# A change to a kernel

A Trainium2 kernel in raw Bass. Each change is traced through the code before it is run; then its result is given, and at the end why.

## The inputs

From the reference program:

~~~python
kernel_name = 'mk_perceiver_d1_seqx_r4_77a807'
~~~

The reference program's inputs, by name, type and shape:

~~~text
x: float32 [64, 32, 256]
ctx_768: float32 [64, 257, 192]
mask_1x1xSxS2_bk0: bool [1, 1, 32, 257]
L0_xattn_ln_gamma: float32 [256]
L0_xattn_ln_beta: float32 [256]
L0_xattn_Wq: float32 [256, 1024]
L0_xattn_Wkv: float32 [192, 2048]
L0_xattn_Wo: float32 [1024, 256]
L0_xattn_bo: float32 [256]
L0_attn_ln_gamma: float32 [256]
L0_attn_ln_beta: float32 [256]
L0_attn_W_qkv: float32 [256, 768]
L0_attn_b_qkv: float32 [768]
L0_attn_W_proj: float32 [256, 256]
L0_attn_b_proj: float32 [256]
L0_ffn_W_r: float32 [256, 256]
L0_ffn_W_k: float32 [256, 256]
L0_ffn_W_v: float32 [256, 256]
L0_ffn_mu_r: float32 [256]
L0_ffn_mu_k: float32 [256]
~~~

## The kernel

This version passes the check below. Parts that the changes do not touch are left out, as marked.

~~~python
from contextlib import ExitStack
import concourse.bass as bass
from concourse import mybir
ALU = mybir.AluOpType
ACT = mybir.ActivationFunctionType
AX = mybir.AxisListType
F32 = mybir.dt.float32
F32R = mybir.dt.float32r
I32 = mybir.dt.int32
U8 = mybir.dt.uint8
P = 128
NB, NQ, DM = 64, 32, 256
NK, DC = 257, 192
NKF = 256
NH, DH = 16, 64
SH, SD = 16, 16
GB = 8
NG = NB // GB
TOK = GB * NQ
XT_TILES = TOK // P
HT = 4
NT = NH // HT
NPAIR = NH // 2
NCTX = 4
EPS = 1e-5
BIG = 3.0e38
MASKED = 1.0e30
EXP_MAX = -87.0
RSQRT_SEED = float(0x5F3759DF)
NEWTON = 3
QK = [job for p in range(0, NPAIR, 2) for job in (("main", p), ("main", p + 1), ("tail", p))]
STEPS = [
    "CT XB OT0 S0 A0 R1 N1 P0 OT1 S1 A1 S2 R0 OT2 P1 A2 N0 S3 OT3 A3 AC A4".split(),
    "CT WO0 S0 R1 N1 P0 S1 WO1 S2 R0 P1 B0 N0 S3 B1 AC B2".split(),
    "CT B3 B4 S0 R1 T2 N1 P0 XT S1 S2 R0 QT P1 N0 X1 Q0 S3 AC KT".split(),
    "CT KM0 S0 R1 VR N1 P0 KM1 S1 SC0 S2 E0 R0 Q1 P1 KM2 N0 S3 KM3 SC1 AC SM0 E1 W0".split(),
    "CT SM1 W1 S0 R1 Q2 N1 P0 S1 PT0 S2 R0 P1 PT1 N0 S3 AC PV".split(),
    "CT S0 R1 Q3 N1 P0 T4 S1 S2 R0 PJ P1 C0 N0 S3 C1 AC C2".split(),
    "CT C3 C4 T3 S0 R1 M0 N1 P0 M1 S1 S2 R0 FR P1 LV0 N0 EZ S3 FK KA AC".split(),
    "LV1 S0 R1 SG N1 P0 S1 FV YO S2 R0 P1 N0 S3 AC".split(),
    "R1 N1 K0 P0 K1 K2 P1 K3 K4 K5 AC K6 LT K7 CT K8 K9 K10 K11".split(),
]
FLOW = [name for step in STEPS for name in step]
AUX = ["CT0"]
for j, step in enumerate(STEPS[:GB]):
    AUX += [f"CT{j + 1}" if name == "CT" else name for name in step if name in ("CT", "LV0", "LV1")]
AUX.append("LT")
PRE = [name for name in FLOW if name in ("XT", "Q0", "Q1", "Q2", "Q3")]
POST = [name for name in FLOW if name in (
    "OT0", "OT1", "OT2", "OT3", "WO0", "WO1", "T2", "QT", "KT", "VR", "SC0", "SC1", "PT0", "PT1", "PV", "T4",
    "PJ", "T3", "FR", "FK", "FV")]
FOR_PRE = PRE + ["A0", "A1", "A2", "A3", "A4"] + [f"K{n}" for n in range(len(QK))]
CORE = ("CT", "S0", "S1", "S2", "S3", "R0", "R1", "N0", "N1", "P0", "P1", "AC", "LV0", "LV1", "LT")
ON_DVE = ("OT1", "OT3", "P0")
LN_LINKS = 5 + 3 * NEWTON
def perceiver_layer(nc, x, ctx_in, mask, g1, be1, Wq, Wkv, Wo, bo, g2, be2, Wqkv, bqkv, Wproj, bproj,
                    Wr, Wk, Wv, mur, muk, out):
    with ExitStack() as es:
        def sb(name, shape, dt=F32):
            return es.enter_context(nc.sbuf_tensor(name, shape, dt))
        def sem(name):
            return es.enter_context(nc.semaphore(name))
        def psum(name):
            return es.enter_context(nc.psum_tensor(name, [P, 512], F32))
        wq = sb("wq", [P, 2, NH * DH])
        nwk = sb("nwk", [P, NH, P])
        nwkt = sb("nwkt", [P, NPAIR, P])
        wvn = sb("wvn", [P, NH * DH])
        wvb = sb("wvb", [P, NPAIR, P])
        wo = sb("wo", [P, NPAIR, DM])
# ... lines 71 to 76 left out
        G1, B1, G2, B2, MUR, MUK, MUR1, MUK1 = range(8)
# ... lines 78 to 88 left out
        left_h = sb("left_h", [P, 2, NB], F32R)
        left_l = sb("left_l", [P, 2, NB], F32R)
        leftr = sb("leftr", [P, 2, 16, GB])
        cx_in = [sb(f"cx_in{r}", [P, 2, 256]) for r in range(NCTX)]
        cT_h = [sb(f"cT_h{r}", [P, 2, NK + 1], F32R) for r in range(2)]
        cT_l = [sb(f"cT_l{r}", [P, 2, NK + 1], F32R) for r in range(2)]
        qk_h = sb("qk_h", [P, GB, NH * NQ], F32R)
        qk_l = sb("qk_l", [P, GB, NH * NQ], F32R)
        qk_t = sb("qk_t", [P, GB, NH * NQ], F32R)
        sm = sb("sm", [P, 2, NK])
        nmx = sb("nmx", [P, 2, NT])
        ssum = sb("ssum", [P, 2, NT])
        rsum = sb("rsum", [P, 2, NT])
        pr = [sb(f"pr{r}", [P, NT, NK]) for r in range(2)]
        prT = sb("prT", [P, 2, NH * NQ])
        lastp = sb("lastp", [P, NT, GB])
        spread = sb("spread", [P, GB, NQ])
        lv = sb("lv", [P, NH, DH])
        acm = sb("acm", [P, NH, TOK])
        act_ = sb("act_", [P, NPAIR, TOK])
        xn = sb("xn", [P, 2, DM])
        xnT = sb("xnT", [P, 2, TOK])
        qT = sb("qT", [P, NPAIR, TOK])
        xb = sb("xb", [P, 2, DM])
        x1 = sb("x1", [P, 2, DM])
        x2 = x1
        hn = sb("hn", [P, 2, DM])
        hT = sb("hT", [P, 2, TOK])
        q2T = sb("q2T", [P, 2, TOK])
        kT2 = hn
        kM = sb("kM", [P, 2, 8, P])
# ... lines 120 to 142 left out
        score = [psum("score0"), psum("score1")]
        probT, ac_main, ac_tail, aux, pre, post = (psum(n) for n in ("probT", "ac_main", "ac_tail", "aux", "pre", "post"))
        qk_bank = [score[0], score[1], pre]
        banks = [score[0], score[1], probT, ac_main, ac_tail, aux, pre, post]
        consts_made, ident_made, zeroed = sem("consts_made"), sem("ident_made"), sem("zeroed")
        weights_in, staged_in, mask_in, small_in = sem("weights_in"), sem("staged_in"), sem("mask_in"), sem("small_in")
        setup_full, setup_copied, left_upper = sem("setup_full"), sem("setup_copied"), sem("left_upper")
        waits_passed = sem("waits_passed")
        x_in, xres_in, stored = sem("x_in"), sem("xres_in"), sem("stored")
        ctx_loaded = [sem(f"ctx_loaded{r}") for r in range(NCTX)]
        left_ready, col_ready = sem("left_ready"), sem("col_ready")
        aux_full, aux_free = sem("aux_full"), sem("aux_free")
        pre_full, pre_free = sem("pre_full"), sem("pre_free")
        post_full, post_free = sem("post_full"), sem("post_free")
        qk_full, qk_upper, qk_split, ctx_upper, kM_ready = (sem(n) for n in ("qk_full", "qk_upper", "qk_split", "ctx_upper", "kM_ready"))
        scores_done, scores_masked, exp_done = sem("scores_done"), sem("scores_masked"), sem("exp_done")
        recip_done, probs_ready, lastp_ready = sem("recip_done"), sem("probs_ready"), sem("lastp_ready")
        probT_full, probT_copied = sem("probT_full"), sem("probT_copied")
        ac_done, acm_copied, act_copied = sem("ac_done"), sem("acm_copied"), sem("act_copied")
        ln_link = [sem(f"ln_link{n}") for n in range(3)]
        ln_ready = [sem(f"ln_ready{n}") for n in range(3)]
        xb_ready, x1b_ready, smx_ready = sem("xb_ready"), sem("x1b_ready"), sem("smx_ready")
        sexp_done, ssum_done, srecip_done, p2_ready = sem("sexp_done"), sem("ssum_done"), sem("srecip_done"), sem("p2_ready")
        half_mixed, mixed = sem("half_mixed"), sem("mixed")
        ka_ready, er_exp, er_one, r_ready = sem("ka_ready"), sem("er_exp"), sem("er_one"), sem("r_ready")
        y_ready = sem("y_ready")
        x_rows = x.rearrange("b n c -> (b n) c")
        out_rows = out.rearrange("b n c -> (b n) c")
        def token_rows(t, g):
            return t[bass.ds(g * TOK, TOK), :].rearrange("(a p) c -> p a c", p=P)
        def after(eng, s, value):
            if isinstance(value, int) and value <= 0:
                return
            eng.wait_ge(s, value)
        def alone(eng):
            eng.sem_inc(waits_passed)
        def nth(jobs, name, g):
            return g * len(jobs) + jobs.index(name) + 1
        def groups(eng, group):
            group(0, True, False)
            group(1, True, True)
            with eng.Fori(2, NG - 1) as g:
                group(g, True, True)
            group(NG - 1, False, True)
        def group_jobs(g, has_pre, has_post):
            for j, step in enumerate(STEPS):
                for name in step:
                    if name in CORE:
                        if not (j == 0 and name in ("R1", "N1", "P0", "P1", "AC")) and not (j == GB and name == "CT" and not has_pre):
                            yield j, name, g
                    elif name in FOR_PRE:
                        if has_pre:
                            yield j, name, g + 1
                    elif has_post:
                        yield j, name, g - 1
        def next_sequence(g, j):
            return g * GB + j + 1 if j < GB else (g + 1) * GB
        def next_context(g, j):
            return (f"CT{j + 1}", g) if j < GB - 1 else ("CT0", g + 1)
        def closing_jobs():
            for name in FLOW:
                if name not in CORE and name not in FOR_PRE:
                    yield name
        es.enter_context(nc.allow_non_contiguous_dma(reason="per-channel vectors, one element to a partition"))
        block = es.enter_context(nc.Block())
        N_WEIGHTS, N_STAGED, N_SMALL, N_SETUP, N_ZEROED = 7, 7, 9, 9, 5
        @block.sync
        def _(sp):
            def load_ctx(b, slot):
                rows = ctx_in[bass.ds(b, 1), 0:NKF, :].rearrange("o (k p) c -> p (o k) c", p=P)
                sp.dma_start(cx_in[slot][:, :, 0:DC], rows).then_inc(ctx_loaded[slot], 16)
                sp.dma_start(cx_in[slot][:, :, DC:256], rows[:, :, P:DC]).then_inc(ctx_loaded[slot], 16)
            def column(v):
                return v.rearrange("(k p) -> p k", p=P)
            sp.dma_start(xn[:], token_rows(x_rows, 0)).then_inc(x_in, 16)
            sp.dma_start(wk_main, Wkv[0:P, 0:NH * DH]).then_inc(staged_in, 16)
            sp.dma_start(wk_tail, Wkv[P:DC, 0:NH * DH]).then_inc(staged_in, 16)
            sp.dma_start(left_in[:, 0:DC], ctx_in[:, NKF, :]).then_inc(staged_in, 16)
            sp.dma_start(left_in[:, DC:256], ctx_in[:, NKF, P:DC]).then_inc(staged_in, 16)
            for n, w in enumerate((Wr, Wk, Wv)):
                sp.dma_start(ffn_in[n], w.rearrange("(k p) c -> p k c", p=P)).then_inc(staged_in, 16)
            for n, v in ((G1, g1), (B1, be1), (G2, g2), (B2, be2), (MUR, mur), (MUK, muk)):
                sp.dma_start(cols[:, n, :], column(v)).then_inc(small_in, 16)
            sp.dma_start(bcol[:], column(bqkv)).then_inc(small_in, 16)
# ... lines 227 to 242 left out
            def store(g):
                sp.wait_ge(y_ready, g + 1)
                sp.dma_start(token_rows(out_rows, g), yo[:]).then_inc(stored, 16)
            def load_residual(g):
                after(sp, y_ready, g)
                sp.dma_start(xb[:], token_rows(x_rows, g)).then_inc(xres_in, 16)
            def group(g, has_pre, has_post):
                if has_pre:
                    sp.wait_ge(pre_full, nth(PRE, "XT", g))
                    sp.dma_start(xn[:], token_rows(x_rows, g + 1)).then_inc(x_in, 16)
                if has_post:
                    load_residual(g - 1)
                for j in range(GB if has_pre else GB - NCTX):
                    sp.wait_ge(ac_done, g * GB + j + 1)
                    load_ctx(g * GB + j + NCTX, j % NCTX)
                if has_post:
                    store(g - 1)
# ... lines 260 to 264 left out
        def _(pool):
# ... lines 266 to 278 left out
            def columns(b, name):
                after(pool, scores_done, (b - 1) * NT)
                alone(pool)
                r = int(name[2]) % 2
                pool.tensor_copy(cT_h[r][:, :, NKF], left_h[:, :, bass.ds(b, 1)].rearrange("p k o -> p (k o)"))
                pool.tensor_copy(cT_l[r][:, :, NKF], left_l[:, :, bass.ds(b, 1)].rearrange("p k o -> p (k o)")).then_inc(col_ready, 1)
            def normalise(g, j, half):
                pool.wait_ge(recip_done, 2 * (g * GB + j) + half + 1)
                alone(pool)
                for t in (2 * half, 2 * half + 1):
                    p = pr[j % 2][:, t, :]
                    last = pool.tensor_scalar(p, p, rsum[:, j % 2, t:t + 1], poison[:, 0:1], ALU.mult, ALU.mult)
                last.then_inc(probs_ready, 1)
                if half == 1:
                    if j == 0:
                        after(pool, aux_full, g * len(AUX))
                    pool.wait_ge(probs_ready, 2 * (g * GB + j) + 2)
                    alone(pool)
                    pool.tensor_copy(lastp[:, :, j], pr[j % 2][:, :, NKF]).then_inc(lastp_ready, 1)
            def job(name, g):
                if name == "XB":
                    pool.wait_ge(xres_in, 16 * (g + 1))
                    for a in range(2):
                        last = pool.tensor_tensor(xb[:, a, :], xb[:, a, :], bo_row[:], ALU.add)
                    last.then_inc(xb_ready, 1)
                elif name == "X1":
                    pool.wait_ge(post_free, nth(POST, "WO1", g))
                    for a in range(2):
                        last = pool.tensor_tensor(xb[:, a, :], x1[:, a, :], bp_row[:], ALU.add)
                    last.then_inc(x1b_ready, 1)
                elif name in ("W0", "W1"):
                    a = int(name[1])
                    pool.wait_ge(srecip_done, 2 * g + a + 1)
                    pool.tensor_tensor(sc[:, a], sc[:, a], rs2[:, a, :].unsqueeze(2).broadcast_to([P, SH, NQ]),
                                       ALU.mult).then_inc(p2_ready, 1)
                elif name == "KA":
                    pool.wait_ge(post_free, nth(POST, "FK", g))
                    pool.tensor_tensor(ka, kr, kr, ALU.mult).then_inc(ka_ready, 1)
                elif name == "YO":
                    pool.wait_ge(post_free, nth(POST, "FV", g))
                    after(pool, stored, 16 * g)
                    pool.tensor_tensor(yo[:], er, x2[:], ALU.add).then_inc(y_ready, 1)
            def group(g, has_pre, has_post):
                after(pool, aux_full, g * len(AUX))
                alone(pool)
                pool.tensor_copy(leftr[:], left[:, :, bass.ds(g * GB, GB)].unsqueeze(2).broadcast_to([P, 2, 16, GB])).then_inc(left_ready, 1)
                for j, name, own in group_jobs(g, has_pre, has_post):
                    if name == "CT":
                        columns(next_sequence(g, j), next_context(g, j)[0])
                    elif name in ("N0", "N1"):
                        half = int(name[1])
                        normalise(g, j - half, half)
                    else:
                        job(name, own)
            pool.wait_ge(setup_copied, N_SETUP)
            pool.wait_ge(consts_made, 7)
            pool.wait_ge(weights_in, 16 * N_WEIGHTS)
            columns(0, "CT0")
            groups(pool, group)
            for name in closing_jobs():
                job(name, NG - 1)
        @block.tensor
        def _(pe):
            pe.wait_ge(ident_made, 2)
            pe.wait_ge(staged_in, 16 * N_STAGED)
            pe.transpose(banks[0][:, 0:NB], left_in[:, 0:P], ident[0:NB, 0:NB])
            pe.transpose(banks[0][:, NB:2 * NB], left_in[:, P:256], ident[0:NB, 0:NB]).then_inc(setup_full, 1)
            for n in range(4):
                for i in range(2):
                    pair = slice((2 * n + i) * P, (2 * n + i + 1) * P)
                    pe.transpose(banks[1 + n][:, i * DC:i * DC + P], wk_main[:, pair], ident[:])
                    last = pe.transpose(banks[1 + n][:, i * DC + P:(i + 1) * DC], wk_tail[:, pair], ident[0:64, 0:64])
                last.then_inc(setup_full, 1)
            for n in range(3):
# ... lines 353 to 361 left out
            def transposes(bank, src):
                for a in range(2):
                    for k in range(2):
                        last = pe.transpose(bank[:, k * TOK + a * P:k * TOK + (a + 1) * P], src[:, a, k * P:(k + 1) * P], ident[:])
                return last
# ... lines 367 to 380 left out
            def qk_job(n, g):
                bank = qk_bank[n % 3]
                if n == 0:
                    after(pe, scores_masked, g * GB * NT)
                    pe.wait_ge(pre_free, nth(PRE, "Q3", g))
                if n >= 3:
                    pe.wait_ge(qk_split, g * len(QK) + n - 2)
# ... lines 388 to 395 left out
            def aux_job(name, g):
                after(pe, aux_free, nth(AUX, name, g) - 1)
                if name[:2] == "CT":
                    j = int(name[2])
                    pe.wait_ge(ctx_loaded[j % NCTX], g * 32 * (GB // NCTX) + 32 * (j // NCTX + 1))
                    for m in range(2):
                        for k in range(2):
# ... lines 403 to 410 left out
                else:
                    pe.wait_ge(lastp_ready, (g + 1) * GB)
                    last = pe.transpose(aux[0:NT * GB, 0:P], lastp[:].rearrange("p t b -> p (t b)"), ident[:])
                last.then_inc(aux_full, 1)
            def scores(g, j, t):
                n = j * NT + t
                if n == 0:
                    pe.wait_ge(qk_split, (g + 1) * len(QK))
                elif n >= 2:
                    pe.wait_ge(scores_masked, g * GB * NT + n - 1)
                if t == 0:
                    pe.wait_ge(aux_free, nth(AUX, f"CT{j}", g))
                    pe.wait_ge(col_ready, g * GB + j + 1)
                tile = slice(t * P, (t + 1) * P)
                c_h, c_l = cT_h[j % 2], cT_l[j % 2]
                products = [(qk_h, c_h[:, 0]), (qk_h, c_l[:, 0]), (qk_l, c_h[:, 0]), (qk_t, c_h[:, 1]), (qk_t, c_l[:, 1])]
                for i, (q, c) in enumerate(products):
                    last = pe.matmul(score[t % 2][:, 0:NK + 1], q[:, j, tile], c, start=(i == 0), stop=(i == len(products) - 1))
                last.then_inc(scores_done, 1)
            def prob_transposes(g, j, half):
                n = 2 * (g * GB + j) + half
                pe.wait_ge(probs_ready, n + 1)
                after(pe, probT_copied, n)
                for m in range(2):
                    for i in range(2):
                        last = pe.transpose(probT[:, m * 256 + i * P:m * 256 + (i + 1) * P],
                                            pr[j % 2][:, 2 * half + i, m * P:(m + 1) * P], ident[:])
                last.then_inc(probT_full, 1)
            def weigh(g, j):
                pe.wait_ge(probT_copied, 2 * (g * GB + j) + 2)
                after(pe, acm_copied, g * GB + j)
                after(pe, act_copied, g * GB + j)
                c = cx_in[j % NCTX]
                for m in range(2):
                    pe.matmul(ac_main[:], c[:, m, 0:P], prT[:, m, :], start=(m == 0), stop=(m == 1))
                    by_pair = prT[:, m, :].rearrange("p (n r q) -> p n r q", r=2, q=NQ)
                    for r in range(2):
                        last = pe.matmul(ac_tail[r * 64:r * 64 + 64, 0:TOK], c[:, m, P:DC], by_pair[:, :, r, :],
                                         start=(m == 0), stop=(m == 1))
                last.then_inc(ac_done, 1)
            def post_job(name, g):
                if name not in POST:
                    return
                after(pe, post_free, nth(POST, name, g) - 1)
                if name[:2] == "SC":
                    pe.wait_ge(kM_ready, 4 * g + 2 * int(name[2]) + 2)
                if name[:2] == "OT":
                    n = int(name[2])
                    if n == 0:
                        pe.wait_ge(acm_copied, (g + 1) * GB)
                        pe.wait_ge(act_copied, (g + 1) * GB)
                        pe.wait_ge(aux_free, (g + 1) * len(AUX))
                    for i in range(2):
                        p, half = 2 * n + i, slice(i * TOK, (i + 1) * TOK)
                        for r in range(2):
                            pe.matmul(post[r * 64:r * 64 + 64, half], wvn[:, (2 * p + r) * DH:(2 * p + r + 1) * DH],
                                      acm[:, 2 * p + r, :], start=True, stop=False)
                        pe.matmul(post[:, half], wvb[:, p, :], act_[:, p, :], start=False, stop=False)
                        last = pe.matmul(post[:, half], lv[:, 2 * p:2 * p + 2, :].rearrange("p h d -> p (h d)"),
                                         spread[:].rearrange("p b q -> p (b q)"), start=False, stop=True)
# ... lines 471 to 539 left out
                last.then_inc(post_full, 1)
            def group(g, has_pre, has_post):
                for j, name, own in group_jobs(g, has_pre, has_post):
                    if name == "CT":
# ... lines 544 to 567 left out
        def _(act):
            act.wait_ge(setup_full, 1)
            act.activation(left[:].rearrange("p k b -> p (k b)"), banks[0][:, 0:2 * NB], ACT.Copy)
            act.activation(left_h[:].rearrange("p k b -> p (k b)"), banks[0][:, 0:2 * NB], ACT.Copy).then_inc(left_upper, 1)
            for n, w in enumerate((wrT, wkT, wvT)):
                act.wait_ge(setup_full, 6 + n)
                act.activation(w[:].rearrange("p k d -> p (k d)"), banks[5 + n][:], ACT.Copy).then_inc(setup_copied, 1)
            act.wait_ge(small_in, 16 * N_SMALL)
            def pre_job(name, g):
                act.wait_ge(pre_full, nth(PRE, name, g))
                if name == "XT":
                    for k in range(2):
                        last = act.activation(xnT[:, k, :], pre[:, k * TOK:(k + 1) * TOK], ACT.Identity,
                                              bias=cols[:, B1, k:k + 1], scale=cols[:, G1, k:k + 1])
                else:
                    n = int(name[1])
                    last = act.activation(qT[:, 2 * n:2 * n + 2, :].rearrange("p n t -> p (n t)"), pre[:], ACT.Copy)
                last.then_inc(pre_free, 1)
            def qk_copy(n, g):
# ... lines 587 to 589 left out
                if kind == "main":
                    dst = qk_h[:, :, 2 * p * NQ:(2 * p + 2) * NQ].rearrange("p b (i q) -> p b i q", q=NQ)
                    act.activation(dst, src, ACT.Copy).then_inc(qk_upper, 1)
                else:
                    for r in range(2):
                        rows = slice(r * 64, r * 64 + 64)
                        dst = qk_t[rows, :, 2 * p * NQ:(2 * p + 4) * NQ].rearrange("p b (i r q) -> p b i r q", r=2, q=NQ)[:, :, :, r]
                        last = act.activation(dst, src[rows], ACT.Copy)
                    last.then_inc(qk_upper, 1)
            def context(b, name, g):
                act.wait_ge(aux_full, nth(AUX, name, g))
                after(act, scores_done, (b - 1) * NT)
                r = int(name[2]) % 2
                act.activation(cT_h[r][:, :, 0:NKF], aux[:].rearrange("p (k m) -> p k m", k=2), ACT.Copy).then_inc(ctx_upper, 1)
            def exponent(g, j, t):
                act.wait_ge(scores_masked, g * GB * NT + j * NT + t + 1)
                if t == 0:
                    after(act, probT_full, 2 * (g * GB + j - 1))
                    after(act, lastp_ready, g * GB + j - 1)
                act.activation(pr[j % 2][:, t, :], sm[:, t % 2, :], ACT.Exp, bias=nmx[:, j % 2, t:t + 1], scale=-1.0,
                               accum_out=ssum[:, j % 2, t:t + 1]).then_inc(exp_done, 1)
            def prob_copy(g, j, half):
                act.wait_ge(probT_full, 2 * (g * GB + j) + half + 1)
                if half == 0:
                    after(act, ac_done, g * GB + j)
                act.activation(prT[:, :, half * 256:(half + 1) * 256], probT[:].rearrange("p (m c) -> p m c", m=2),
                               ACT.Copy).then_inc(probT_copied, 1)
            def weighed(g, j):
                act.wait_ge(ac_done, g * GB + j + 1)
                act.activation(acm[:, :, j * NQ:(j + 1) * NQ], ac_main[:].rearrange("p (h q) -> p h q", q=NQ),
                               ACT.Copy).then_inc(acm_copied, 1)
            def post_job(name, g):
                if name in ON_DVE or name not in ("OT0", "OT1", "OT2", "OT3", "T2", "QT", "KT", "E0", "E1", "PT0", "PT1", "PV", "T4", "T3", "FK", "EZ"):
                    return
                if name in ("E0", "E1"):
                    a = int(name[1])
                    act.wait_ge(post_free, nth(POST, f"SC{a}", g))
                    act.activation(sc[:, a], sc[:, a], ACT.Exp, scale=float(SD) ** -0.5).then_inc(sexp_done, 1)
                    return
                if name == "EZ":
                    act.wait_ge(post_free, nth(POST, "FR", g))
                    act.activation(er, er, ACT.Exp, scale=-1.0).then_inc(er_exp, 1)
                    return
                act.wait_ge(post_full, nth(POST, name, g))
                if name[:2] == "OT":
                    n = int(name[2])
                    last = act.activation(qT[:, 2 * n:2 * n + 2, :].rearrange("p n t -> p (n t)"), post[:], ACT.Copy)
                elif name == "T2":
                    for k in range(2):
                        last = act.activation(hT[:, k, :], post[:, k * TOK:(k + 1) * TOK], ACT.Identity,
                                              bias=cols[:, B2, k:k + 1], scale=cols[:, G2, k:k + 1])
                elif name == "QT":
                    for k in range(2):
                        last = act.activation(q2T[:, k, :], post[:, k * TOK:(k + 1) * TOK], ACT.Identity, bias=bcol[:, k:k + 1])
                elif name == "KT":
                    for k in range(2):
                        last = act.activation(kT2[:, k, :], post[:, k * TOK:(k + 1) * TOK], ACT.Identity, bias=bcol[:, 2 + k:3 + k])
                elif name[:2] == "PT":
                    last = act.activation(p2T[:, int(name[2])].rearrange("p c q -> p (c q)"), post[:], ACT.Copy)
                elif name == "PV":
                    last = act.activation(cv[:].rearrange("p a c -> p (a c)"), post[:], ACT.Copy)
                elif name == "T4":
                    for k in range(2):
                        last = act.activation(cvT[:, k, :], post[:, k * TOK:(k + 1) * TOK], ACT.Identity, bias=bcol[:, 4 + k:5 + k])
                elif name == "T3":
                    last = act.activation(x3T[:, :, :, 1:NQ + 1], post[:].rearrange("p (k b q) -> p k b q", k=2, q=NQ), ACT.Copy)
                elif name == "FK":
                    after(act, ka_ready, g)
                    last = act.activation(kr.rearrange("p k t -> p (k t)"), post[:], ACT.Relu)
                last.then_inc(post_free, 1)
            def group(g, has_pre, has_post):
                for j, name, own in group_jobs(g, has_pre, has_post):
                    if name == "CT":
                        context(next_sequence(g, j), *next_context(g, j))
                    elif name in ("S0", "S1", "S2", "S3"):
                        exponent(g, j, int(name[1]))
                    elif name in ("P0", "P1"):
                        if name not in ON_DVE:
                            prob_copy(g, j - 1, int(name[1]))
                    elif name == "AC":
                        weighed(g, j - 1)
                    elif name in PRE:
                        pre_job(name, own)
                    elif name[0] == "K" and name in FOR_PRE:
                        qk_copy(int(name[1:]), own)
                    elif name not in CORE:
                        post_job(name, own)
            for name in PRE:
                pre_job(name, 0)
            for n in range(len(QK)):
                qk_copy(n, 0)
            context(0, "CT0", 0)
            groups(act, group)
            for name in closing_jobs():
                post_job(name, NG - 1)
        @block.vector
        def _(dve):
# ... lines 687 to 698 left out
            dve.tensor_tensor(left_l[:].rearrange("p k b -> p (k b)"), banks[0][:, 0:2 * NB],
                              left_h[:].rearrange("p k b -> p (k b)"), ALU.subtract).then_inc(setup_copied, 1)
            dve.wait_ge(zeroed, 2)
            for n in range(4):
# ... lines 703 to 711 left out
                def linked(i):
                    dve.wait_ge(ln_link[n], g * LN_LINKS + i)
# ... lines 714 to 742 left out
            def norm_input(stage, g):
                if stage == 0:
                    dve.wait_ge(x_in, 16 * (g + 1))
                layer_norm(0, stage, g, xn, xn, 1.0 + EPS, EPS * EPS)
            def qk_lower(n, g):
# ... lines 748 to 750 left out
                if kind == "main":
                    upper, dst = (t[:, :, 2 * p * NQ:(2 * p + 2) * NQ].rearrange("p b (i q) -> p b i q", q=NQ) for t in (qk_h, qk_l))
                    dve.tensor_tensor(dst, src, upper, ALU.subtract).then_inc(qk_split, 1)
                else:
                    heads = qk_t[:, :, 2 * p * NQ:(2 * p + 4) * NQ].rearrange("p b (i r q) -> p b i r q", r=2, q=NQ)
# ... lines 756 to 759 left out
            def ctx_lower(b, name, g):
                dve.wait_ge(ctx_upper, b + 1)
                r = int(name[2]) % 2
                dve.tensor_tensor(cT_l[r][:, :, 0:NKF], aux[:].rearrange("p (k m) -> p k m", k=2),
                                  cT_h[r][:, :, 0:NKF], ALU.subtract).then_inc(aux_free, 1)
            def mask_scores(g, j, t):
                n = g * GB * NT + j * NT + t
                dve.wait_ge(scores_done, n + 1)
                after(dve, exp_done, n - 1)
                alone(dve)
                dve.tensor_tensor_reduce(sm[:, t % 2, :], score[t % 2][:, 0:NK], mbias[:], DH ** -0.5, BIG,
                                         ALU.add, ALU.min, nmx[:, j % 2, t:t + 1]).then_inc(scores_masked, 1)
            def reciprocals(g, j, half):
                dve.wait_ge(exp_done, g * GB * NT + j * NT + 2 * half + 2)
                s = slice(2 * half, 2 * half + 2)
                dve.reciprocal(rsum[:, j % 2, s], ssum[:, j % 2, s]).then_inc(recip_done, 1)
            def prob_copy(g, j, half):
                dve.wait_ge(probT_full, 2 * (g * GB + j) + half + 1)
                if half == 0:
                    after(dve, ac_done, g * GB + j)
                dve.tensor_copy(prT[:, :, half * 256:(half + 1) * 256], probT[:].rearrange("p (m c) -> p m c", m=2)).then_inc(probT_copied, 1)
            def weighed(g, j):
                dve.wait_ge(ac_done, g * GB + j + 1)
                dve.tensor_copy(act_[:, :, j * NQ:(j + 1) * NQ],
                                ac_tail[:, 0:TOK].rearrange("p (n q) -> p n q", q=NQ)).then_inc(act_copied, 1)
            def aux_job(name, g):
                if name[:2] == "LV":
                    n = int(name[2])
                    dve.wait_ge(aux_full, nth(AUX, name, g))
                    keep = leftm[:, 2 * n:2 * n + 2].rearrange("p t r -> p (t r)").unsqueeze(2).broadcast_to([P, 8, DH])
                    dve.tensor_tensor(lv[:, 8 * n:8 * n + 8, :], aux[:].rearrange("p (h d) -> p h d", d=DH), keep,
                                      ALU.mult).then_inc(aux_free, 1)
                elif name == "LT":
                    dve.wait_ge(aux_full, nth(AUX, name, g))
                    for r in range(4):
                        own = aux[0:NQ, r * NQ:(r + 1) * NQ].unsqueeze(1).broadcast_to([NQ, GB, NQ])
# ... lines 796 to 798 left out
            def post_job(name, g):
                if name[:2] == "OT" and name in ON_DVE:
                    n = int(name[2])
                    dve.wait_ge(post_full, nth(POST, name, g))
                    dve.tensor_copy(qT[:, 2 * n:2 * n + 2, :].rearrange("p n t -> p (n t)"), post[:]).then_inc(post_free, 1)
                elif name in ("WO0", "WO1"):
                    a = int(name[2])
                    dve.wait_ge(post_full, nth(POST, name, g))
                    dve.wait_ge(xb_ready, g + 1)
                    after(dve, y_ready, g)
                    dve.tensor_tensor(x1[:, a, :], post[:, 0:DM], xb[:, a, :], ALU.add).then_inc(post_free, 1)
                elif name[0] == "B":
                    if name == "B0":
                        dve.wait_ge(post_free, nth(POST, "WO1", g))
                    layer_norm(1, int(name[1]), g, x1, hn, 1.0 + EPS, EPS * EPS)
                elif name[:2] == "KM":
                    a, c = divmod(int(name[2]), 2)
                    if name == "KM0":
                        dve.wait_ge(post_free, nth(POST, "KT", g))
                    if name == "KM2":
                        dve.wait_ge(post_full, nth(POST, "SC0", g))
                    dve.tensor_tensor(kM[:, c], kT2[:, c, a * P:(a + 1) * P].unsqueeze(1).broadcast_to([P, 8, P]),
                                      headm[:].unsqueeze(2).broadcast_to([P, 8, P]), ALU.mult).then_inc(kM_ready, 1)
                elif name[:2] == "SC":
                    a = int(name[2])
                    dve.wait_ge(post_full, nth(POST, name, g))
                    rows = post[:].rearrange("p (h k) -> p h k", k=NQ)
                    dve.tensor_reduce(smx[:, a, :], rows, AX.X, ALU.max).then_inc(smx_ready, 1)
                    dve.wait_ge(smx_ready, 2 * g + a + 1)
                    dve.tensor_tensor(sc[:, a], rows, smx[:, a, :].unsqueeze(2).broadcast_to([P, SH, NQ]),
                                      ALU.subtract).then_inc(post_free, 1)
                elif name[:2] == "SM":
                    a = int(name[2])
# ... lines 832 to 837 left out
                elif name == "VR":
                    dve.wait_ge(post_full, nth(POST, name, g))
                    for r in range(4):
                        rows = slice(r * NQ, (r + 1) * NQ)
# ... lines 842 to 844 left out
                elif name == "PJ":
                    dve.wait_ge(post_full, nth(POST, name, g))
                    dve.wait_ge(x1b_ready, g + 1)
                    dve.tensor_tensor(x2[:].rearrange("p a c -> p (a c)"), post[:], xb[:].rearrange("p a c -> p (a c)"),
                                      ALU.add).then_inc(post_free, 1)
                elif name[0] == "C":
                    if name == "C0":
                        dve.wait_ge(post_free, nth(POST, "PJ", g))
                    layer_norm(2, int(name[1]), g, x2, hn, 1.0, EPS)
                elif name == "M0":
                    dve.wait_ge(post_free, nth(POST, "T3", g))
                    for s, (mu, mu1) in enumerate(((MUR, MUR1), (MUK, MUK1))):
                        for k in range(2):
# ... lines 858 to 869 left out
                elif name == "FR":
                    dve.wait_ge(post_full, nth(POST, name, g))
                    after(dve, y_ready, g)
                    dve.tensor_scalar(er.rearrange("p a c -> p (a c)"), post[:], EXP_MAX, None, ALU.max).then_inc(post_free, 1)
                elif name == "SG":
# ... lines 875 to 877 left out
                    dve.reciprocal(er, er).then_inc(r_ready, 1)
                elif name == "FV":
                    dve.wait_ge(post_full, nth(POST, name, g))
                    dve.wait_ge(r_ready, g + 1)
                    dve.tensor_tensor(er.rearrange("p a c -> p (a c)"), post[:], er.rearrange("p a c -> p (a c)"),
                                      ALU.mult).then_inc(post_free, 1)
            def group(g, has_pre, has_post):
                for j, name, own in group_jobs(g, has_pre, has_post):
                    if name == "CT":
                        ctx_lower(next_sequence(g, j), *next_context(g, j))
                    elif name in ("S0", "S1", "S2", "S3"):
                        mask_scores(g, j, int(name[1]))
                    elif name in ("R0", "R1"):
                        half = int(name[1])
                        reciprocals(g, j - half, half)
                    elif name in ("P0", "P1"):
                        if name in ON_DVE:
                            prob_copy(g, j - 1, int(name[1]))
                    elif name == "AC":
                        weighed(g, j - 1)
                    elif name in ("LV0", "LV1", "LT"):
                        aux_job(name, g)
                    elif name in FOR_PRE:
                        if name[0] == "A":
                            norm_input(int(name[1]), own)
                        elif name[0] == "K":
                            qk_lower(int(name[1:]), own)
                    elif name not in CORE:
                        post_job(name, own)
            dve.wait_ge(small_in, 16 * N_SMALL)
            dve.tensor_scalar(cols[:, MUR1:MUK1 + 1, :], cols[:, MUR:MUK + 1, :], -1.0, 1.0, ALU.mult, ALU.add).then_inc(consts_made, 1)
            dve.wait_ge(consts_made, 7)
            for stage in range(5):
# ... lines 911 to 917 left out
_INS = ["x", "ctx_768", "mask_1x1xSxS2_bk0", "L0_xattn_ln_gamma", "L0_xattn_ln_beta", "L0_xattn_Wq", "L0_xattn_Wkv",
        "L0_xattn_Wo", "L0_xattn_bo", "L0_attn_ln_gamma", "L0_attn_ln_beta", "L0_attn_W_qkv", "L0_attn_b_qkv",
        "L0_attn_W_proj", "L0_attn_b_proj", "L0_ffn_W_r", "L0_ffn_W_k", "L0_ffn_W_v", "L0_ffn_mu_r", "L0_ffn_mu_k"]
_OUTS = [((NB, NQ, DM), "float32")]
def kernel(**inputs):
# ... lines 923 to 928 left out
    for name in _INS:
        a = _np.ascontiguousarray(inputs[name])
        arrays[f"in_{name}_dram"] = a
        args.append(nc.dram_tensor(f"in_{name}_dram", a.shape, _mybir.dt.from_np(a.dtype), kind="ExternalInput").ap())
    for i, (shape, dtype) in enumerate(_OUTS):
        dt = _mybir.dt.from_np(_np.dtype(dtype))
        args.append(nc.dram_tensor(f"out_{i}_dram", shape, dt, kind="ExternalOutput").ap())
# ... lines 936 to 939 left out
~~~

## The check

Each version is built for the chip and then run in the instruction-level simulator with its race detector on. The run must end, and the outputs must be finite and agree with the reference within bounds. A version can fail by a data race, a semaphore race, a deadlock, NaN or inf, wrong values, a read of memory that it has not written, or a refusal by the build. The simulator fills memory that was never written with NaN and refuses most reads of bytes that still belong to an earlier tile.

## Change 1, to the kernel above

~~~diff
--- before.py
+++ after.py
@@ -30,15 +30,15 @@
 NEWTON = 3
 QK = [job for p in range(0, NPAIR, 2) for job in (("main", p), ("main", p + 1), ("tail", p))]
 STEPS = [
-    "CT XB OT0 S0 A0 R1 N1 P0 OT1 S1 A1 S2 R0 OT2 P1 A2 N0 S3 OT3 A3 AC A4".split(),
-    "CT WO0 S0 R1 N1 P0 S1 WO1 S2 R0 P1 B0 N0 S3 B1 AC B2".split(),
-    "CT B3 B4 S0 R1 T2 N1 P0 XT S1 S2 R0 QT P1 N0 X1 Q0 S3 AC KT".split(),
-    "CT KM0 S0 R1 VR N1 P0 KM1 S1 SC0 S2 E0 R0 Q1 P1 KM2 N0 S3 KM3 SC1 AC SM0 E1 W0".split(),
-    "CT SM1 W1 S0 R1 Q2 N1 P0 S1 PT0 S2 R0 P1 PT1 N0 S3 AC PV".split(),
-    "CT S0 R1 Q3 N1 P0 T4 S1 S2 R0 PJ P1 C0 N0 S3 C1 AC C2".split(),
-    "CT C3 C4 T3 S0 R1 M0 N1 P0 M1 S1 S2 R0 FR P1 LV0 N0 EZ S3 FK KA AC".split(),
-    "LV1 S0 R1 SG N1 P0 S1 FV YO S2 R0 P1 N0 S3 AC".split(),
-    "R1 N1 K0 P0 K1 K2 P1 K3 K4 K5 AC K6 LT K7 CT K8 K9 K10 K11".split(),
+    "CT XB OT0 S0 A0 R1 N1 P0 U0 L0 OT1 S1 CU CL A1 S2 R0 OT2 P1 U1 L1 A2 N0 S3 OT3 A3 AC A4".split(),
+    "CT WO0 S0 R1 N1 P0 U0 L0 S1 CU CL WO1 S2 R0 P1 U1 L1 B0 N0 S3 B1 AC B2".split(),
+    "CT B3 B4 S0 R1 T2 N1 P0 U0 L0 XT S1 CU CL S2 R0 QT P1 U1 L1 N0 X1 Q0 S3 AC KT".split(),
+    "CT KM0 S0 R1 VR N1 P0 U0 L0 KM1 S1 CU CL SC0 S2 E0 R0 Q1 P1 U1 L1 KM2 N0 S3 KM3 SC1 AC SM0 E1 W0".split(),
+    "CT SM1 W1 S0 R1 Q2 N1 P0 U0 L0 S1 CU CL PT0 S2 R0 P1 U1 L1 PT1 N0 S3 AC PV".split(),
+    "CT S0 R1 Q3 N1 P0 U0 L0 T4 S1 CU CL S2 R0 PJ P1 U1 L1 C0 N0 S3 C1 AC C2".split(),
+    "CT C3 C4 T3 S0 R1 M0 N1 P0 U0 L0 M1 S1 CU CL S2 R0 FR P1 U1 L1 LV0 N0 EZ S3 FK KA AC".split(),
+    "LV1 S0 R1 SG N1 P0 U0 L0 S1 CU CL FV YO S2 R0 P1 U1 L1 N0 S3 AC".split(),
+    "R1 N1 K0 P0 U0 L0 K1 K2 P1 U1 L1 K3 K4 K5 AC K6 LT K7 CT K8 K9 K10 K11".split(),
 ]
 FLOW = [name for step in STEPS for name in step]
 AUX = ["CT0"]
@@ -50,8 +50,9 @@
     "OT0", "OT1", "OT2", "OT3", "WO0", "WO1", "T2", "QT", "KT", "VR", "SC0", "SC1", "PT0", "PT1", "PV", "T4",
     "PJ", "T3", "FR", "FK", "FV")]
 FOR_PRE = PRE + ["A0", "A1", "A2", "A3", "A4"] + [f"K{n}" for n in range(len(QK))]
-CORE = ("CT", "S0", "S1", "S2", "S3", "R0", "R1", "N0", "N1", "P0", "P1", "AC", "LV0", "LV1", "LT")
-ON_DVE = ("OT1", "OT3", "P0")
+CORE = ("CU", "CL", "U0", "U1", "L0", "L1", "CT", "S0", "S1", "S2", "S3", "R0", "R1", "N0", "N1", "P0", "P1", "AC", "LV0", "LV1", "LT")
+ON_DVE = ("OT1", "OT3", "P0", "P1")
+LOWER_ON_DVE = ()
 LN_LINKS = 5 + 3 * NEWTON
 def perceiver_layer(nc, x, ctx_in, mask, g1, be1, Wq, Wkv, Wo, bo, g2, be2, Wqkv, bqkv, Wproj, bproj,
                     Wr, Wk, Wv, mur, muk, out):
@@ -101,6 +102,10 @@
         rsum = sb("rsum", [P, 2, NT])
         pr = [sb(f"pr{r}", [P, NT, NK]) for r in range(2)]
         prT = sb("prT", [P, 2, NH * NQ])
+        prT_h = sb("prT_h", [P, 2, NH * NQ], F32R)
+        prT_l = sb("prT_l", [P, 2, NH * NQ], F32R)
+        c_h = [sb(f"c_h{r}", [P, 2, P], F32R) for r in range(2)]
+        c_l = [sb(f"c_l{r}", [P, 2, P], F32R) for r in range(2)]
         lastp = sb("lastp", [P, NT, GB])
         spread = sb("spread", [P, GB, NQ])
         lv = sb("lv", [P, NH, DH])
@@ -158,6 +163,8 @@
         scores_done, scores_masked, exp_done = sem("scores_done"), sem("scores_masked"), sem("exp_done")
         recip_done, probs_ready, lastp_ready = sem("recip_done"), sem("probs_ready"), sem("lastp_ready")
         probT_full, probT_copied = sem("probT_full"), sem("probT_copied")
+        prob_upper, prob_lower = sem("prob_upper"), sem("prob_lower")
+        c_upper, c_lower = sem("c_upper"), sem("c_lower")
         ac_done, acm_copied, act_copied = sem("ac_done"), sem("acm_copied"), sem("act_copied")
         ln_link = [sem(f"ln_link{n}") for n in range(3)]
         ln_ready = [sem(f"ln_ready{n}") for n in range(3)]
@@ -188,7 +195,7 @@
             for j, step in enumerate(STEPS):
                 for name in step:
                     if name in CORE:
-                        if not (j == 0 and name in ("R1", "N1", "P0", "P1", "AC")) and not (j == GB and name == "CT" and not has_pre):
+                        if not (j == 0 and name in ("R1", "N1", "P0", "P1", "U0", "U1", "L0", "L1", "AC")) and not (j == GB and name == "CT" and not has_pre):
                             yield j, name, g
                     elif name in FOR_PRE:
                         if has_pre:
@@ -203,6 +210,21 @@
             for name in FLOW:
                 if name not in CORE and name not in FOR_PRE:
                     yield name
+        def context_lower(eng, g, j):
+            eng.wait_ge(c_upper, g * GB + j + 1)
+            eng.tensor_tensor(c_l[j % 2][:], cx_in[j % NCTX][:, :, 0:P], c_h[j % 2][:], ALU.subtract).then_inc(c_lower, 1)
+        def prob_lower_part(eng, g, j, half):
+            n = 2 * (g * GB + j) + half + 1
+            eng.wait_ge(prob_upper, n)
+            cut = slice(half * 256, (half + 1) * 256)
+            eng.tensor_tensor(prT_l[:, :, cut], prT[:, :, cut], prT_h[:, :, cut], ALU.subtract).then_inc(prob_lower, 1)
+        def lower_parts(eng, name, g, j, mine):
+            if not mine:
+                return
+            if name == "CL":
+                context_lower(eng, g, j)
+            else:
+                prob_lower_part(eng, g, j - 1, int(name[1]))
         es.enter_context(nc.allow_non_contiguous_dma(reason="per-channel vectors, one element to a partition"))
         block = es.enter_context(nc.Block())
         N_WEIGHTS, N_STAGED, N_SMALL, N_SETUP, N_ZEROED = 7, 7, 9, 9, 5
@@ -328,6 +350,8 @@
                     elif name in ("N0", "N1"):
                         half = int(name[1])
                         normalise(g, j - half, half)
+                    elif name in ("CL", "L0", "L1"):
+                        lower_parts(pool, name, g, j, name not in LOWER_ON_DVE)
                     else:
                         job(name, own)
             pool.wait_ge(setup_copied, N_SETUP)
@@ -437,16 +461,23 @@
                                             pr[j % 2][:, 2 * half + i, m * P:(m + 1) * P], ident[:])
                 last.then_inc(probT_full, 1)
             def weigh(g, j):
-                pe.wait_ge(probT_copied, 2 * (g * GB + j) + 2)
+                n = 2 * (g * GB + j) + 2
                 after(pe, acm_copied, g * GB + j)
                 after(pe, act_copied, g * GB + j)
-                c = cx_in[j % NCTX]
+                pe.wait_ge(probT_copied, n)
                 for m in range(2):
-                    pe.matmul(ac_main[:], c[:, m, 0:P], prT[:, m, :], start=(m == 0), stop=(m == 1))
                     by_pair = prT[:, m, :].rearrange("p (n r q) -> p n r q", r=2, q=NQ)
                     for r in range(2):
-                        last = pe.matmul(ac_tail[r * 64:r * 64 + 64, 0:TOK], c[:, m, P:DC], by_pair[:, :, r, :],
-                                         start=(m == 0), stop=(m == 1))
+                        pe.matmul(ac_tail[r * 64:r * 64 + 64, 0:TOK], cx_in[j % NCTX][:, m, P:DC], by_pair[:, :, r, :],
+                                  start=(m == 0), stop=(m == 1))
+                pe.wait_ge(c_lower, g * GB + j + 1)
+                pe.wait_ge(prob_upper, n)
+                for m in range(2):
+                    pe.matmul(ac_main[:], c_h[j % 2][:, m, :], prT_h[:, m, :], start=(m == 0), stop=False)
+                    pe.matmul(ac_main[:], c_l[j % 2][:, m, :], prT_h[:, m, :], start=False, stop=False)
+                pe.wait_ge(prob_lower, n)
+                for m in range(2):
+                    last = pe.matmul(ac_main[:], c_h[j % 2][:, m, :], prT_l[:, m, :], start=False, stop=(m == 1))
                 last.then_inc(ac_done, 1)
             def post_job(name, g):
                 if name not in POST:
@@ -614,6 +645,14 @@
                     after(act, ac_done, g * GB + j)
                 act.activation(prT[:, :, half * 256:(half + 1) * 256], probT[:].rearrange("p (m c) -> p m c", m=2),
                                ACT.Copy).then_inc(probT_copied, 1)
+            def prob_upper_part(g, j, half):
+                act.wait_ge(probT_copied, 2 * (g * GB + j) + half + 1)
+                cut = slice(half * 256, (half + 1) * 256)
+                act.activation(prT_h[:, :, cut], prT[:, :, cut], ACT.Copy).then_inc(prob_upper, 1)
+            def context_upper(g, j):
+                act.wait_ge(aux_full, nth(AUX, f"CT{j}", g))
+                after(act, ac_done, g * GB + j - 1)
+                act.activation(c_h[j % 2][:], cx_in[j % NCTX][:, :, 0:P], ACT.Copy).then_inc(c_upper, 1)
             def weighed(g, j):
                 act.wait_ge(ac_done, g * GB + j + 1)
                 act.activation(acm[:, :, j * NQ:(j + 1) * NQ], ac_main[:].rearrange("p (h q) -> p h q", q=NQ),
@@ -666,6 +705,10 @@
                     elif name in ("P0", "P1"):
                         if name not in ON_DVE:
                             prob_copy(g, j - 1, int(name[1]))
+                    elif name in ("U0", "U1"):
+                        prob_upper_part(g, j - 1, int(name[1]))
+                    elif name == "CU":
+                        context_upper(g, j)
                     elif name == "AC":
                         weighed(g, j - 1)
                     elif name in PRE:
@@ -890,6 +933,8 @@
                     elif name in ("R0", "R1"):
                         half = int(name[1])
                         reciprocals(g, j - half, half)
+                    elif name in ("CL", "L0", "L1"):
+                        lower_parts(dve, name, g, j, name in LOWER_ON_DVE)
                     elif name in ("P0", "P1"):
                         if name in ON_DVE:
                             prob_copy(g, j - 1, int(name[1]))
~~~

### Trace

**1. The diff, in order.**
- `STEPS`: adds `U0 L0` after every `P0`, `U1 L1` after every `P1`, and `CU CL` after `S1` in steps 0 to 7.
- `CORE` gains the six names. `ON_DVE` gains `P1`. `LOWER_ON_DVE = ()`.
- SBUF: `prT_h`, `prT_l` [128,2,512] F32R; `c_h`, `c_l`, two each of [128,2,128] F32R.
- Four semaphores: `prob_upper`, `prob_lower`, `c_upper`, `c_lower`.
- `group_jobs`: `U0 U1 L0 L1` are skipped at j == 0.
- Helpers `context_lower`, `prob_lower_part`, `lower_parts`.
- Pool and vector dispatch `CL L0 L1`.
- `weigh`: tail products first, then six F32R products into `ac_main`.
- ACT: `prob_upper_part`, `context_upper` and their dispatch.

**2. Name lists.** Could the longer `FLOW` shift any `nth` count? `PRE` and `POST` filter by explicit names, and `AUX` takes only `CT`, `LV0`, `LV1`. None of the six names enters them. `closing_jobs` skips `CORE`, so the tail yields none.

**3. Dispatch.**
- Pool: `CU`, `U0`, `U1` reach `job`, which matches nothing, as happens for `S0`. `CL`, `L0`, `L1` run there, since `name not in LOWER_ON_DVE` is true.
- Vector: `mine` is False, so `lower_parts` returns. `CU` and `U*` stop at `elif name not in CORE`.
- ACT: `CL` and `L*` match no branch.
- Tensor: the group body is mostly left out; the printed `post_job` returns on `if name not in POST`.

Each new job therefore runs once, on one engine, on the printed lines.

**4. `P1` moved to the vector engine.** ACT skips it by `if name not in ON_DVE`, and the vector group runs it. `probT_copied` now has one incrementing engine: context 0 gives 1 and 2, context 1 gives 3 and 4, context 63 gives 127 and 128. Does half 1 overwrite `prT` under the previous weigh? Only half 0 waits on `ac_done`, with g*GB+j, but half 1 comes later on the same vector queue, which the Trainium skill calls strict FIFO. The wait in front of half 0 has therefore passed. `probT` is refilled only after `after(pe, probT_copied, n)`. No ordering is lost.

**5. `prT` and its two new readers.** `U` waits `probT_copied` at 2*(g*GB+j)+half+1, so it reads finished bytes. `L` waits `prob_upper` at the same number and reads `prT` and `prT_h`. The next context's `P0` rewrites `prT` after `ac_done`. Could `L1` still be reading? The tensor queue passes `pe.wait_ge(prob_lower, n)`, with n = 2*(g*GB+j)+2, before the matmul that increments `ac_done`. All ACT and pool reads therefore precede that increment.

**6. `prT_h` and `prT_l` reuse.** For context 1, `U0` waits `probT_copied` ≥ 3; that increment follows the vector wait `ac_done` ≥ 1, after all context 0 matmuls. `L0` follows `U0`. In the middle, g = 3, j = 4 (context 28): `U0` waits 57 and the vector waits `ac_done` ≥ 28. Last, context 63: 127 and 63. The same chain holds each time.

**7. `c_h`, `c_l`, and `cx_in`.** Has the DMA landed when ACT reads `cx_in[j % NCTX]`? `context_upper` waits for `CT{j}` on `aux_full`; the tensor engine issues that job after `pe.wait_ge(ctx_loaded[j % NCTX], ...)`, counting 32 for the slot's two loads. So it has.

Reuse of the pair: j = 2 in group 0 waits `ac_done` ≥ 1, the weigh of context 0, the previous user of `c_h[0]`. For g = 1, j = 0 it waits 7, the weigh of context 6, again slot 0. Context 63 waits 62, context 61's weigh, slot 1. For j = 0 and 1 of group 0 the values are −1 and 0, which `after` skips. `c_l` inherits the order through `c_upper`.

The reload of `cx_in[j % NCTX]` waits for `ac_done` at g*GB+j+1, which follows `c_lower` on the tensor engine. Both new reads are covered.

**8. First reads.** `U` fills [0:256] and [256:512] of `prT_h` in both m planes; `L` does the same for `prT_l`. `c_h` and `c_l` are written whole. `weigh` requires `c_lower` ≥ g*GB+j+1 and both prob counts at n. No unwritten column is reached. In `scores`, `c_h, c_l = ...` are locals of that function, so `weigh` still sees the new buffers.

**9. PSUM groups.** `ac_tail` has m = 0 then 1, with r choosing partitions 0–63 or 64–127. The halves use different quadrants, which the Trainium skill's PSUM page treats as independent zero regions. `ac_main` starts only at m = 0 of the first product; the remaining five add to it, and the last has `stop`. Interleaved waits start no second group in that bank. Both bank readers wait `ac_done`, on the last `ac_main` matmul; matmuls complete in program order, so the tail is finished too. Restart still waits `acm_copied` and `act_copied`.

**10. Legality and values.** c_h·p_h + c_l·p_h + c_h·p_l omits only c_l·p_l, second order. Stationary [128,128] and moving [128,512] are both F32R, with one full bank of fp32 output. ACT rounds the upper parts; pool subtracts SBUF operands and writes F32R. Pool touches no PSUM here. Element counts agree: 2×256 for probabilities, 2×128 for context. The tail keeps plain fp32 on both sides.

**11. Deadlock.** Step j, list order: `N1` (j−1), `P0`, `U0`, `L0`, `S1`, `CU`, `CL`, `S2`, `R0`, `P1`, `U1`, `L1`, `N0`, ..., `AC`. Does pool block itself? `L0` needs `U0`, then `P0`'s copy, then transposes fed by `probs_ready` from `N0` (previous step), earlier on pool. `L1` needs `P1`, whose transposes need `N1` and the first copy. `CL` needs `CU`, which needs a `CT` of an earlier step and the previous step's `AC`. `AC` in step j weighs j−1, whose `CL` was in step j−1. Step 8 needs only the context 7 pair, made in step 7, and has no `CU`. Every printed dependency points backward in the list. The exact tensor placement in `group` is left out.

**12. Space.** Growth is 4096 + 4096 + 2048 + 2048 = 12288 bytes per partition. The printed buffers before the change come to roughly 175 KiB; declarations in lines 71–76, 78–88 and 120–142 are left out, so the total cannot be formed. Aliases such as `kT2 = hn` and `x2 = x1` suggest space was being saved, so a refusal remains possible.

**13. Weighing.** No printed access is unordered, and no printed wait lacks its increment. The riskiest new access is ACT's rewrite of `c_h[j % 2]`, closed by `after(act, ac_done, g * GB + j - 1)`. The leading remaining risk is the unseen SBUF total, ahead of the omitted tensor dispatch. The forecast is a pass.

Verdict before the run: it passes the check (chance of passing: 75 in 100).

### Result

The version passed the check.

## Why change 1 passed

A near version failed with a data race:

~~~text
PsumBankConflict: PSUM bank conflict (core 0): Activation READ(probT) and the earlier DVE READ(probT) both use PSUM bank 2, partitions 0-31, and nothing orders them: the earlier instruction is DVE instruction #93 and engine Activation is only synchronized with DVE instructions through #91.
Prior Instruction I-6254 : DVE TensorCopy wait:S[probT_full]>=1 out=[dt.float32@prT_set:[[1024, 128], [512, 2], [1, 256]]] in=[dt.float32@probT_set:[[512, 128], [1, 512]]]  update:S[probT_copied]++1
[cut]
~~~

From that version to this one (the hunks that bear on the fault; 7 others are left out):

~~~diff
--- before.py
+++ after.py
@@ -51,6 +51,6 @@
     "PJ", "T3", "FR", "FK", "FV")]
 FOR_PRE = PRE + ["A0", "A1", "A2", "A3", "A4"] + [f"K{n}" for n in range(len(QK))]
-CORE = ("CU", "CL", "L0", "L1", "CT", "S0", "S1", "S2", "S3", "R0", "R1", "N0", "N1", "P0", "P1", "AC", "LV0", "LV1", "LT")
-ON_DVE = ("OT1", "OT3")
+CORE = ("CU", "CL", "U0", "U1", "L0", "L1", "CT", "S0", "S1", "S2", "S3", "R0", "R1", "N0", "N1", "P0", "P1", "AC", "LV0", "LV1", "LT")
+ON_DVE = ("OT1", "OT3", "P0", "P1")
 LOWER_ON_DVE = ()
 LN_LINKS = 5 + 3 * NEWTON
@@ -646,6 +644,10 @@
                 if half == 0:
                     after(act, ac_done, g * GB + j)
-                act.activation(prT_h[:, :, half * 256:(half + 1) * 256], probT[:].rearrange("p (m c) -> p m c", m=2),
-                               ACT.Copy).then_inc(prob_upper, 1)
+                act.activation(prT[:, :, half * 256:(half + 1) * 256], probT[:].rearrange("p (m c) -> p m c", m=2),
+                               ACT.Copy).then_inc(probT_copied, 1)
+            def prob_upper_part(g, j, half):
+                act.wait_ge(probT_copied, 2 * (g * GB + j) + half + 1)
+                cut = slice(half * 256, (half + 1) * 256)
+                act.activation(prT_h[:, :, cut], prT[:, :, cut], ACT.Copy).then_inc(prob_upper, 1)
             def context_upper(g, j):
                 act.wait_ge(aux_full, nth(AUX, f"CT{j}", g))
@@ -702,5 +704,8 @@
                         exponent(g, j, int(name[1]))
                     elif name in ("P0", "P1"):
-                        prob_copy(g, j - 1, int(name[1]))
+                        if name not in ON_DVE:
+                            prob_copy(g, j - 1, int(name[1]))
+                    elif name in ("U0", "U1"):
+                        prob_upper_part(g, j - 1, int(name[1]))
                     elif name == "CU":
                         context_upper(g, j)
~~~

The weak spot is `probT`, one PSUM bank that each half of the probabilities passes through. In the near version ACT and the vector engine both read it for every half: ACT's `prob_copy` wrote `prT_h` straight from `probT`, while the vector engine copied `probT` to `prT`. The message names these two readers in PSUM bank 2, with ACT synchronized only through DVE instruction #91 while the vector copy is #93. By the message, two engines reading one bank unordered is a conflict; the PSUM skill page likewise counts reads against reads as collisions.

This version has one reader per half. `ON_DVE = ("OT1", "OT3", "P0", "P1")` with ACT's `if name not in ON_DVE` keeps ACT off `probT`. ACT now forms the upper part from SBUF, `act.activation(prT_h[:, :, cut], prT[:, :, cut], ACT.Copy)`, after `act.wait_ge(probT_copied, 2 * (g * GB + j) + half + 1)`, which the vector copy increments. The tensor engine refills the bank only after `after(pe, probT_copied, n)`.

Before the change P1 was read on ACT and P0 on the vector engine. That was safe because they were different halves: ACT's wait on `probT_full` for half 1 followed transposes that had waited for half 0's `probT_copied`.

On a chip. No chip run of this version is shown, and a pass in the simulator leaves that open.

The trace in hindsight. The forecast was right. Steps 4 and 5 decide it: ACT skips `P1`, and `U` reads `prT` only after `probT_copied`. Neither asks about two engines reading the `probT` bank, and step 13 ranks the rewrite of `c_h` as riskiest, so the trace gives the deciding facts without naming the risk.

Step 11 is false in "the previous step's `AC`": in a later group, j = 1 follows step 0, whose `AC` is skipped, and the needed `ac_done` ≥ g*GB comes from step 8 of the group before. At j = 0 the needed g*GB − 1 comes from step 7, two steps back. The dependency still points backward.

Step 3 and step 11 rested on the left-out tensor `group`; the pass settles that placement in the simulator, and step 12's open SBUF total.

To carry over. When a change gives a PSUM bank another reader on a second engine, check that a semaphore orders the two reads, or that the second engine reads the SBUF copy after the first engine's completion count.
